# A change to a kernel

A Trainium2 kernel in raw Bass. Each change is traced through the code before it is run; then its result is given, and at the end why.

## The inputs

From the reference program:

~~~python
kernel_name = 'mk_metaformer_d2_conv_nchw256_7f2a2e'
~~~

The reference program's inputs, by name, type and shape:

~~~text
x: float32 [2, 256, 48, 48]
L0_conv_w_qkv: float32 [768, 256]
L0_conv_w_lepe: float32 [256, 1, 3, 3]
L0_conv_b_lepe: float32 [256]
L0_conv_w_proj: float32 [256, 256]
L0_conv_b_proj: float32 [256]
L0_ffn_Wr: float32 [256, 8]
L0_ffn_br: float32 [8]
L0_ffn_ln_g: float32 [8, 256]
L0_ffn_ln_b: float32 [8, 256]
L0_ffn_W1: float32 [8, 256, 1024]
L0_ffn_b1: float32 [8, 1024]
L0_ffn_W2: float32 [8, 1024, 256]
L0_ffn_b2: float32 [8, 256]
L1_conv_Wq: float32 [256, 256]
L1_conv_Wk: float32 [256, 256]
L1_conv_Wv: float32 [256, 256]
L1_conv_Wout: float32 [256, 768]
L1_conv_bout: float32 [256]
L1_ffn_router_w: float32 [8, 256]
L1_ffn_w1: float32 [8, 256, 256]
L1_ffn_b1: float32 [8, 256]
L1_ffn_w2: float32 [8, 256, 256]
L1_ffn_b2: float32 [8, 256]
~~~

## The kernel

This version passes the check below. Parts that the changes do not touch are left out, as marked.

~~~python
from contextlib import ExitStack
import concourse.bass as bass
from concourse import mybir
F32 = mybir.dt.float32
F16 = mybir.dt.float16
ALU = mybir.AluOpType
ACT = mybir.ActivationFunctionType
AX = mybir.AxisListType
ds = bass.ds
P = 128
B, C, HW = 2, 256, 48
N = HW * HW
T = B * N
CT = C // P
HEADS, HD = 8, 32
CH = 8 * HW
NCH = T // CH
QC = N // CH
KT = N // P
TT = T // P
SUB = CH // P
PAIRS = B * HEADS // 2
SCALE = float(HD) ** -0.5
E = 8
# ... lines 25 to 29 left out
    def sem(self, name):
        self.n += 1
        self.phase.append(self.nc.alloc_semaphore(name=f"{name}_{self.n}"))
        return self.phase[-1]
# ... lines 34 to 46 left out
        for sem in self.phase:
            self.nc.release_semaphore(sem)
        self.phase.clear()
    def sb(self, ctx, name, shape, dt=F32):
        self.n += 1
        return ctx.enter_context(self.nc.sbuf_tensor(f"{name}_{self.n}", shape, dt))
    def ps(self, ctx, name, shape, dt=F32):
# ... lines 54 to 61 left out
def layer_norm(core, src, hi, lo, ones, eps_tile, keep32=None, add_back=False, one=None):
# ... lines 63 to 143 left out
        loaded = [core.sem("loaded") for _ in pairs]
# ... lines 145 to 160 left out
def project(core, xh, xl, wqk, wv, qk_dram, v_dram, v_cm, sigmoid, k_tok=None):
# ... lines 162 to 164 left out
    with ExitStack() as ctx:
# ... lines 166 to 189 left out
        def _(pe):
            with pe.Fori(0, NCH) as c:
                chunk = ds(c * CH, CH)
                for m in range(4):
                    pe.wait_ge(lo_ready, 4 * c + 1)
                    for k in range(CT):
                        w = ds((m * CT + k) * P, P)
                        mm = split_matmul(pe, qk_ps[:, m, 0:CH], wqk_hi[:, w], wqk_lo[:, w],
                                          xh[:, k, chunk], xl[:, k, chunk], k == 0, k == CT - 1)
                    mm.then_inc(qk_made, 1)
                if v_cm is not None:
                    for m in range(CT):
                        pe.wait_ge(vcm_taken, 2 * c + 1)
                        for k in range(CT):
                            mm = split_matmul(pe, v_ps[:, m, 0:CH], wv_hi[:, k, m * P:(m + 1) * P],
# ... lines 205 to 207 left out
                if k_tok is not None:
                    for t in range(SUB):
                        pe.wait_ge(kt_gated, 2 * c + 1)
                        out = v_ps[:, t // 2, (t % 2) * C:(t % 2 + 1) * C].rearrange("p (m c) -> p m c", m=CT)
                        tok = ds(c * CH + t * P, P)
                        for k in range(CT):
                            half = [w[:].rearrange("p (m k c) -> p m k c", k=CT, c=P)[:, CT:2 * CT, k, :] for w in (wqk_hi, wqk_lo)]
                            pe.matmul(out, xh[:, k, tok], half[0], start=k == 0, stop=False)
                            pe.matmul(out, xl[:, k, tok], half[0], start=False, stop=False)
                            mm = pe.matmul(out, xh[:, k, tok], half[1], start=False, stop=k == CT - 1)
                        mm.then_inc(kt_made, 1)
                for t in range(SUB):
                    pe.wait_ge(vt_taken, 2 * c + 1)
                    out = vt_ps[:, t // 2, (t % 2) * C:(t % 2 + 1) * C]
                    tok = ds(c * CH + t * P, P)
                    for k in range(CT):
                        pe.matmul(out, xh[:, k, tok], wv_hi[:, k, :], start=k == 0, stop=False)
                        pe.matmul(out, xl[:, k, tok], wv_hi[:, k, :], start=False, stop=False)
                        mm = pe.matmul(out, xh[:, k, tok], wv_lo[:, k, :], start=False, stop=k == CT - 1)
                    mm.then_inc(vt_made, 1)
        @block.scalar
        def _(act):
            with act.Fori(0, NCH // 2) as i:
                for b in range(2):
# ... lines 232 to 235 left out
                    for m in range(4):
                        act.wait_ge(qk_made, 4 * c + m + 2)
                        if sigmoid:
                            act.activation(gate[:, b, m], qk_ps[:, m, 0:CH], ACT.Sigmoid).then_inc(gated, 1)
                            act.wait_ge(gated, 4 * c + m + 2)
                            act.activation(hi[:, b, m], gate[:, b, m], ACT.Copy).then_inc(hi_ready, 1)
                        else:
                            act.activation(hi[:, b, m], qk_ps[:, m, 0:CH], ACT.Copy).then_inc(hi_ready, 1)
                    if v_cm is not None:
                        for m in range(CT):
                            act.wait_ge(vcm_made, 2 * c + m + 2)
                            act.activation(v_cm[:, m, ds(c * CH, CH)], v_ps[:, m, 0:CH],
                                           ACT.Copy).then_inc(vcm_taken, 1)
                    if k_tok is not None:
# ... lines 250 to 255 left out
                        act.activation(k_tok[0][:, ds(c * SUB, SUB), :], k_gate[:, b], ACT.Copy).then_inc(kt_hi, 1)
# ... lines 257 to 260 left out
        def _(dve):
            with dve.Fori(0, NCH // 2) as i:
                for b in range(2):
# ... lines 264 to 273 left out
                    if sigmoid:
                        dve.wait_ge(vt_taken, 2 * c + 2 + 1)
                        dve.tensor_tensor(v_sq[:], v_tok[:, b], v_tok[:, b], ALU.mult).then_inc(v_squared, 1)
                        dve.wait_ge(v_squared, c + 2)
                        dve.tensor_reduce(v_ss[:], v_sq[:].rearrange("p t (h d) -> p t h d", h=HEADS), AX.X,
# ... lines 279 to 282 left out
                        dve.reciprocal(v_inv[:], v_guard[:]).then_inc(v_inverted, 1)
                        dve.wait_ge(v_inverted, c + 2)
                        heads = v_tok[:, b].rearrange("p t (h d) -> p (t h) d", h=HEADS)
                        dve.tensor_tensor(heads, heads,
                                          v_inv[:].rearrange("p t h -> p (t h)").unsqueeze(2).broadcast_to([P, SUB * HEADS, HD]),
                                          ALU.mult).then_inc(v_ready, 1)
        @block.gpsimd
        def _(pool):
            if k_tok is not None:
                with pool.Fori(0, NCH // 2) as i:
                    for b in range(2):
                        c = 2 * i + b
                        pool.wait_ge(kt_hi, c + 2)
                        pool.tensor_tensor(k_tok[1][:, ds(c * SUB, SUB), :], k_gate[:, b],
                                           k_tok[0][:, ds(c * SUB, SUB), :], ALU.subtract).then_inc(kt_lo, 1)
        @block.sync
        def _(sp):
            with sp.Fori(0, NCH // 2) as i:
                for b in range(2):
                    c = 2 * i + b
                    chunk = ds(c * CH, CH)
                    sp.wait_ge(hi_ready, 4 * c + 4 + 1)
                    sp.dma_start(qk_dram[0, :, chunk].rearrange("(m p) t -> p m t", p=P), hi[:, b]).then_inc(hi_stored[b], 16)
                    sp.wait_ge(lo_ready, 4 * c + 4 + 1)
                    sp.dma_start(qk_dram[1, :, chunk].rearrange("(m p) t -> p m t", p=P), lo[:, b]).then_inc(lo_stored[b], 16)
                    if sigmoid:
                        sp.wait_ge(v_ready, c + 2)
                    else:
                        sp.wait_ge(vt_taken, 2 * c + 2 + 1)
                    sp.dma_start(v_dram[chunk, :].rearrange("(t p) c -> p t c", p=P), v_tok[:, b]).then_inc(v_stored[b], 16)
# ... lines 313 to 319 stand in the diff
        ks = [core.sb(ctx, "ks", [PADK, 2, N], F16) for _ in range(2)]
        vs = [core.sb(ctx, "vs", [P, KT, 2 * HD]) for _ in range(2)]
        prob = core.sb(ctx, "prob", [P, 3, 2, CH])
# ... lines 323 to 329 stand in the diff
        s_ps = [core.ps(ctx, "s_ps", [P, 2, 512]) for _ in range(2)]
# ... lines 331 to 346 stand in the diff
                tok = ds(g % B * N, N)
                for h in range(2):
                    row = (g // B * 4 + 2 * b + h) * HD
# ... lines 350 to 363 stand in the diff
                place_max(g, 1)
                sp.wait_ge(valued, (2 * g + 1) * UNITS + 1)
                load(g + 1, 0)
                place_max(g + 1, 0)
                sp.wait_ge(valued, (2 * g + 2) * UNITS + 1)
                load(g + 1, 1)
# ... lines 370 to 459 stand in the diff
                dve.wait_ge(turned, pair + 1)
                dve.tensor_reduce(row_max[:], part_max[:], AX.X, ALU.max).then_inc(row_ready, 1)
# ... lines 462 to 493 stand in the diff
            steps = 2 * len(centre)
            for g in range(GROUPS):
                tile, img = g // B, g % B
                base = g * steps
                image = v_cm[:, tile, img * N:(img + 1) * N].rearrange("p (y x) -> p y x", y=HW)
                total = tap_sum[:].rearrange("p (y x) -> p y x", y=HW)
                single = tap_one[:].rearrange("p (y x) -> p y x", y=HW)
                for n, (dy, dx) in enumerate(centre):
# ... lines 502 to 504 left out
                    tap = w_tap[:, tile, 3 * (dy + 1) + dx + 1:3 * (dy + 1) + dx + 2]
                    tap = tap.unsqueeze(2).broadcast_to([P, y1 - y0, x1 - x0])
                    if n == 0:
                        pool.wait_ge(tap_added, g + 1)
                        pool.tensor_tensor(total, shifted, tap, ALU.mult).then_inc(tap_step, 1)
                        pool.wait_ge(tap_step, base + 2)
                        pool.tensor_tensor(total, total, b_tap[:, tile:tile + 1].unsqueeze(2).broadcast_to([P, HW, HW]),
                                           ALU.add).then_inc(tap_step, 1)
                        continue
                    pool.wait_ge(tap_step, base + 2 * n + 1)
                    pool.tensor_tensor(single[:, y0:y1, x0:x1], shifted, tap, ALU.mult).then_inc(tap_step, 1)
                    pool.wait_ge(tap_step, base + 2 * n + 2)
                    pool.tensor_tensor(total[:, y0:y1, x0:x1], total[:, y0:y1, x0:x1],
                                       single[:, y0:y1, x0:x1], ALU.add).then_inc(tap_step, 1)
                pool.wait_ge(tap_step, base + steps + 1)
                pool.wait_ge(out_done, 2 * QC * (g + 1) + 1)
                part = out_cm[:, g * N:(g + 1) * N]
                pool.tensor_tensor(part, part, tap_sum[:], ALU.add).then_inc(tap_added, 1)
def window_parts(w):
    parts = {}
    for delta in range(-(QC - 1), QC):
        for sub in range(SUB):
            first, last = sub * P // HW, (sub * P + P - 1) // HW
# ... lines 528 to 541 left out
    for kt in range(KT):
# ... lines 543 to 547 left out
def window_norms(core, qk_dram, k_tok, masks, mask_dram, head_sum_dram, rden):
# ... lines 549 to 551 left out
    ROWS = len(WINDOWS) * HEADS
    W = len(WINDOWS)
    with ExitStack() as ctx:
# ... lines 555 to 557 left out
        weighed = core.sb(ctx, "weighed", [P, 3, CH])
        den = core.sb(ctx, "den", [ROWS, CH])
        box_ps = core.ps(ctx, "box_ps", [P, 6, 512])
        den_ps = core.ps(ctx, "den_ps", [P, 2, 512])
        const_in, cleared, boxed, multiplied, summed, guarded, inverted, q_whole = (
            core.sem(n) for n in ("const_in", "cleared", "boxed", "multiplied", "summed", "guarded", "inverted", "q_whole"))
# ... lines 564 to 566 left out
        def _(sp):
            sp.dma_start(masks[:], mask_dram).then_inc(const_in, 16)
            sp.dma_start(head_sum[:], head_sum_dram).then_inc(const_in, 16)
            with sp.Fori(0, NCH) as c:
                for m in range(CT):
                    sp.wait_ge(q_whole, CT * c + 1)
                    for half in range(2):
                        sp.dma_start(q_half[:, m, half], qk_dram[half, m * P:(m + 1) * P, ds(c * CH, CH)]).then_inc(q_in[m], 16)
        @block.tensor
        def _(pe):
# ... lines 577 to 582 left out
            for image in range(B):
                for qc in range(QC):
                    c = image * QC + qc
                    for m in range(CT):
                        for w in range(W):
                            pe.wait_ge(multiplied, CT * W * c + 1)
                            steps = [s for s in window_steps(qc) if w in s[2]]
                            for n, (kt, key, _) in enumerate(steps):
                                r0, r1 = parts[w][key] if n else (0, CH // HW)
                                cols = slice(r0 * HW, r1 * HW)
                                for half in range(2):
                                    mm = pe.matmul(box_ps[:, m * W + w, cols],
# ... lines 595 to 624 left out
def window_attention(core, qk_dram, v_dram, masks, o_dram):
    nc = core.nc
    W = len(WINDOWS)
# ... lines 628 to 641 left out
    RING = 4
    mine = {who: [m for m in range(M) if on_pool[m] == who] for who in (False, True)}
    with ExitStack() as ctx:
        qs = [core.sb(ctx, "qs", [3 * HD, 2, N], F16) for _ in range(2)]
# ... lines 646 to 650 left out
        s_ps = [core.ps(ctx, "s_ps", [P, 2, 512]) for _ in range(2)]
        acc_ps = core.ps(ctx, "acc_ps", [P, W, 512])
        scored, copied, masked_dve, masked_pool, valued, taken = (
            core.sem(n) for n in ("scored", "copied", "masked_dve", "masked_pool", "valued", "taken"))
        masked = {False: masked_dve, True: masked_pool}
        stored = [core.sem("stored") for _ in WINDOWS]
        loaded = [core.sem("loaded") for _ in range(2)]
# ... lines 658 to 692 left out
            def scores(pair, n, b):
                qc, kt, _, _ = plan[n]
                pe.wait_ge(copied, pair * S + (n - 1 if n >= 2 else 0) + 1)
                for h in range(2):
                    mm = pe.matmul(s_ps[n % 2][:, h, 0:CH], ks[b][:, h, kt * P:(kt + 1) * P],
                                   qs[b][:, h, qc * CH:(qc + 1) * CH], start=True, stop=True)
                mm.then_inc(scored, 1)
            def values(pair, b):
                scores(pair, 0, b)
                scores(pair, 1, b)
                for m, (n, w) in enumerate(items):
                    qc, kt, _, hit = plan[n]
                    if w == hit[0] and n + 2 < S:
                        scores(pair, n + 2, b)
                    cols = slice(rows[m][0] * HW, rows[m][1] * HW)
                    who, index = on_pool[m], mine[on_pool[m]].index(m)
                    if first_of[m]:
                        pe.wait_ge(taken, W * (pair * QC + qc) + 1)
                    pe.wait_ge(masked[who], pair * len(mine[who]) + index + 2)
                    for h in range(2):
                        mm = pe.matmul(acc_ps[lane(w) + h * HD:lane(w) + (h + 1) * HD, w, cols],
                                       vs[b][:, kt, h * HD:(h + 1) * HD],
                                       kept[who][:, index % RING, h, cols], start=first_of[m], stop=last_of[m])
                    mm.then_inc(valued, 1)
# ... lines 717 to 723 left out
                def take(qc):
                    for w in range(W):
                        act.wait_ge(stored[w], 16 * (pair * QC + qc) + 1)
                        final = [m for m, (n, v) in enumerate(items) if v == w and plan[n][0] == qc][-1]
                        act.wait_ge(valued, pair * M + final + 2)
                        lanes = slice(lane(w), lane(w) + 2 * HD)
                        act.activation(result[lanes, w], acc_ps[lanes, w, 0:CH], ACT.Copy).then_inc(taken, 1)
# ... lines 731 to 756 left out
def project_out(core, x_cm, weight, bias, tiles, o_cm=None, o_dram=None, rden=None, spread=None):
# ... lines 758 to 763 left out
        made, added, spreaded, scaled = (core.sem(n) for n in ("made", "added", "spreaded", "scaled"))
# ... lines 765 to 813 left out
        small = [P, TT]
        logits, work, hot1, hot2, prob = (core.sb(ctx, n, big) for n in ("logits", "work", "hot1", "hot2", "prob"))
        top, index, total, rest = (core.sb(ctx, n, small) for n in ("top", "index", "total", "rest"))
        l_ps = core.ps(ctx, "l_ps", [P, 512])
        made, step, exped = core.sem("made"), core.sem("step"), core.sem("exped")
# ... lines 819 to 871 left out
def experts(core, x_cm, xh, xl, comb, w1, b1, w2, b2, hidden, ident, one, ln_g=None, ln_b=None):
    nc = core.nc
    MT = hidden // P
    HR = 4
    w1_v = w1.rearrange("e (k p) h -> e p k h", p=P)
    w2_v = w2.rearrange("e (k p) c -> e p k c", p=P)
    with ExitStack() as outer:
        acc = core.sb(outer, "acc", [P, TT, C])
        with ExitStack() as ctx:
# ... lines 881 to 942 left out
            def _(pe):
                if norm:
                    pe.wait_ge(small_in, 48 + 1)
                with pe.Fori(0, E // 2) as i:
                    for b in range(2):
                        e = 2 * i + b
                        if norm:
                            pe.wait_ge(w_in, 32 * (e + 1) + 1)
                            pe.wait_ge(bias_ready, e + 1)
                            for m in range(MT):
                                for k in range(CT):
                                    mm = pe.matmul(bias_ps[:, m:m + 1], w1_in[:, k, m * P:(m + 1) * P],
                                                   b_all[:, ds(e, 1), k], start=k == 0, stop=k == CT - 1)
                            mm.then_inc(bias_made, 1)
                        with pe.Fori(0, NCH // 2) as j:
                            pe.wait_ge(split, 4 * (e + 1) + 1)
                            for s in range(2):
                                c = e * NCH + 2 * j + s
                                chunk = ds((2 * j + s) * CH, CH)
                                for m in range(MT):
                                    pe.wait_ge(h_ready, 2 * MT * (e * (NCH // 2) + j) + 1) if s * MT + m < HR else \
                                        pe.wait_ge(h_ready, c * MT + m + 1 - HR + 1)
                                    for k in range(CT):
                                        mm = split_matmul(pe, h_ps[:, m % HR, 0:CH] if MT >= HR else h_ps[:, s * MT + m, 0:CH],
# ... lines 967 to 969 left out
                            for s in range(2):
                                c = e * NCH + 2 * j + s
                                pe.wait_ge(h_split, (c + 1) * MT + 1)
                                for t in range(SUB):
                                    pe.wait_ge(y_taken, c * SUB + 1)
                                    tok = slice(t * P, (t + 1) * P)
                                    for m in range(MT):
                                        pe.matmul(y_ps[:, t, 0:C], hh[:, s, m, tok], w2s[b][0][:, m, :], start=m == 0, stop=False)
                                        pe.matmul(y_ps[:, t, 0:C], hl[:, s, m, tok], w2s[b][0][:, m, :], start=False, stop=False)
                                        mm = pe.matmul(y_ps[:, t, 0:C], hh[:, s, m, tok], w2s[b][1][:, m, :],
# ... lines 980 to 1037 left out
def add_tokens(core, x_cm, acc, ident):
    nc = core.nc
    with ExitStack() as ctx:
        stage = core.sb(ctx, "stage", [P, 2, SUB, C])
        t_ps = core.ps(ctx, "t_ps", [P, 2, CT, 512])
        staged, turned, added = core.sem("staged"), core.sem("turned"), core.sem("added")
        block = ctx.enter_context(core.block())
        @block.scalar
        def _(act):
            with act.Fori(0, NCH // 2) as i:
                for b in range(2):
                    act.wait_ge(turned, 2 * i + 1)
                    act.activation(stage[:, b], acc[:, ds((2 * i + b) * SUB, SUB), :], ACT.Copy).then_inc(staged, 1)
        @block.tensor
        def _(pe):
            with pe.Fori(0, NCH // 2) as i:
                for b in range(2):
                    pe.wait_ge(staged, 2 * i + b + 2)
                    pe.wait_ge(added, 2 * i + 1)
                    for t in range(SUB):
                        for k in range(CT):
                            mm = pe.transpose(t_ps[:, b, k, t * P:(t + 1) * P], stage[:, b, t, k * P:(k + 1) * P], ident[:])
                    mm.then_inc(turned, 1)
        @block.vector
        def _(dve):
            with dve.Fori(0, NCH // 2) as i:
                for b in range(2):
                    dve.wait_ge(turned, 2 * i + b + 2)
                    x = x_cm[:, :, ds((2 * i + b) * CH, CH)]
                    dve.tensor_tensor(x, t_ps[:, b, :, 0:CH], x, ALU.add).then_inc(added, 1)
def metaformer(nc, ins, out):
    with ExitStack() as keep:
        core = Core(nc, keep)
        qk_dram = nc.dram_tensor("qk_scratch", [2, 2 * C, T], F16, kind="Internal").ap()
        v_dram = nc.dram_tensor("v_scratch", [T, C], F32, kind="Internal").ap()
# ... lines 1073 to 1075 left out
        ones32 = core.sb(keep, "ones32", [P, HD])
        ident = core.sb(keep, "ident", [P, P])
        iota = core.sb(keep, "iota", [P, E])
        eps5, eps6 = core.sb(keep, "eps5", [P, 1]), core.sb(keep, "eps6", [P, 1])
        small = {}
# ... lines 1081 to 1083 left out
        loaded, const_set, ident_zero = core.sem("loaded"), core.sem("const_set"), core.sem("ident_zero")
        with core.block() as block:
            @block.sync
            def _(sp):
                for b in range(B):
                    for k in range(CT):
                        sp.dma_start(x_cm[:, k, b * N:(b + 1) * N], ins["x"][b, k * P:(k + 1) * P, :]).then_inc(loaded, 16)
                for name, src in (("b_proj", "L0_conv_b_proj"), ("b_out", "L1_conv_bout"), ("b_tap", "L0_conv_b_lepe")):
                    sp.dma_start(small[name][:], ins[src]).then_inc(loaded, 16)
                sp.dma_start(small["w_tap"][:], ins["L0_conv_w_lepe"]).then_inc(loaded, 16)
                sp.dma_start(small["br"][:], ins["L0_ffn_br"].broadcast_to([P, E])).then_inc(loaded, 16)
                sp.wait_ge(loaded, 16 * 9 + 1)
            @block.gpsimd
            def _(pool):
                pool.memset(ones[:], 1.0 / C).then_inc(const_set, 1)
                pool.memset(ones32[:], 1.0).then_inc(const_set, 1)
                pool.memset(eps5[:], 1e-5).then_inc(const_set, 1)
                pool.memset(eps6[:], 1e-6).then_inc(const_set, 1)
                pool.memset(ident[:], 0.0).then_inc(ident_zero, 1)
                pool.wait_ge(ident_zero, 1 + 1)
                pool.affine_select(out=ident[:], in_=ident[:], compare_op=ALU.not_equal, fill=1.0, base=0,
                                   pattern=[[-1, P]], channel_multiplier=1).then_inc(const_set, 1)
                pool.iota(iota[:], pattern=[[1, E]], base=0, channel_multiplier=0,
                          allow_small_or_imprecise_dtypes=True).then_inc(const_set, 1)
        core.end_phase()
        with ExitStack() as ctx:
            v_cm = core.sb(ctx, "v_cm", [P, CT, T])
            with ExitStack() as proj:
                xh, xl = core.sb(proj, "xh", [P, CT, T], F16), core.sb(proj, "xl", [P, CT, T], F16)
                wqk = [core.sb(proj, "wqk", [P, 4 * CT * P], F16) for _ in range(2)]
                wv = [core.sb(proj, "wv", [P, CT, C], F16) for _ in range(2)]
                split_weights(core, [(ins["w_qk0"], wqk[0][:], wqk[1][:]), (ins["w_v0"], wv[0][:], wv[1][:])])
                core.end_phase()
                layer_norm(core, x_cm, xh, xl, ones, eps6)
                core.end_phase()
# ... lines 1119 to 1125 stand in the diff
            core.end_phase()
            project_out(core, x_cm, weight, small["b_proj"], CT, o_cm=out_cm[:].rearrange("p (k t) -> p k t", k=CT))
            core.end_phase()
        with ExitStack() as ctx:
            comb = core.sb(ctx, "comb", [P, TT, E])
            xh, xl = core.sb(ctx, "xh", [P, CT, T], F16), core.sb(ctx, "xl", [P, CT, T], F16)
            with ExitStack() as inner:
                t32 = core.sb(inner, "t32", [P, CT, T])
                wr = [core.sb(inner, "wr", [P, CT, E], F16) for _ in range(2)]
                split_weights(core, [(ins["w_r0"], wr[0][:], wr[1][:])])
                core.end_phase()
                layer_norm(core, x_cm, xh, xl, ones, eps5, keep32=t32, one=ones32[:, 0:1])
                core.end_phase()
                route(core, xh, xl, wr, small["br"][:], comb, iota)
# ... lines 1140 to 1142 left out
            experts(core, x_cm, xh, xl, comb, ins["L0_ffn_W1"], ins["L0_ffn_b1"], ins["L0_ffn_W2"], ins["L0_ffn_b2"],
                    1024, ident, ones32[:, 0:1], ins["L0_ffn_ln_g"], ins["L0_ffn_ln_b"])
        with ExitStack() as ctx:
            k_tok = [core.sb(ctx, "k_tok", [P, TT, C], F16) for _ in range(2)]
            with ExitStack() as proj:
# ... lines 1148 to 1150 left out
                split_weights(core, [(ins["w_qk1"], wqk[0][:], wqk[1][:]), (ins["w_v1"], wv[0][:], wv[1][:])])
# ... lines 1152 to 1154 left out
                project(core, xh, xl, wqk, wv, qk_dram, v_dram, None, sigmoid=True, k_tok=k_tok)
                core.end_phase()
            rden = core.sb(ctx, "rden", [P, T])
            with ExitStack() as windows:
                masks = core.sb(windows, "masks", [P, len(window_slots()), CH], F16)
                window_norms(core, qk_dram, k_tok, masks, ins["masks"], ins["head_sum"], rden)
# ... lines 1161 to 1166 left out
            spread = core.sb(ctx, "spread", [P, 3 * CT, P])
            load_weight(core, spread, ins["head_spread"])
            core.end_phase()
            project_out(core, x_cm, weight, small["b_out"], 3 * CT, o_dram=o_dram.rearrange("w c t -> (w c) t"),
                        rden=rden, spread=spread)
# ... lines 1172 to 1186 left out
        with core.block() as block:
            @block.sync
            def _(sp):
                for b in range(B):
                    for k in range(CT):
                        sp.dma_start(out[b, k * P:(k + 1) * P, :], x_cm[:, k, b * N:(b + 1) * N]).then_inc(stored, 16)
                sp.wait_ge(stored, 64 + 1)
def load_weight(core, dst, src):
    loaded = core.sem("weight_loaded")
    with core.block() as block:
        @block.sync
        def _(sp):
            sp.dma_start(dst[:], src).then_inc(loaded, 16)
            sp.wait_ge(loaded, 16 + 1)
def window_masks(np):
    tiles = []
    for w in WINDOWS:
        for delta, sub in window_parts(w):
            key = sub * P + np.arange(P)
            query = np.arange(CH)
# ... lines 1207 to 1209 left out
            tiles.append(seen.astype(np.float16))
    return np.ascontiguousarray(np.stack(tiles, 1))
def kernel(**inputs):
    import numpy as np
    import concourse.bacc as bacc
    from concourse.bass_utils import run_bass_kernel_spmd as run
    a = {k: np.asarray(v) for k, v in inputs.items()}
    def tiled(w):
        return np.ascontiguousarray(w.reshape(-1, P, w.shape[1]).transpose(1, 0, 2))
    def by_channel(v):
        return np.ascontiguousarray(np.moveaxis(v.reshape(*v.shape[:-1], -1, P), -1, 0))
    def by_tile(q, k):
        both = np.concatenate([q, k], 1).reshape(CT, P, 4, P)
        return np.ascontiguousarray(both.transpose(1, 2, 0, 3).reshape(P, 4 * CT * P))
    head_sum = np.zeros((P, 3 * CT, 3 * HEADS), np.float32)
    for k in range(3 * CT):
        for p in range(P):
# ... lines 1227 to 1232 stand in the diff
        "x": a["x"].reshape(B, C, N),
        "w_qk0": by_tile(q0, k0), "w_v0": tiled(v0),
        "w_proj": tiled(a["L0_conv_w_proj"].T), "L0_conv_b_proj": by_channel(a["L0_conv_b_proj"]),
        "L0_conv_w_lepe": tiled(a["L0_conv_w_lepe"].reshape(C, 9)), "L0_conv_b_lepe": by_channel(a["L0_conv_b_lepe"]),
        "w_r0": tiled(a["L0_ffn_Wr"]), "L0_ffn_br": a["L0_ffn_br"].reshape(1, E),
# ... lines 1238 to 1243 stand in the diff
                 "L1_ffn_w1", "L1_ffn_b1", "L1_ffn_w2", "L1_ffn_b2"):
        arrays[name] = by_channel(a[name]) if name.endswith(("ln_g", "ln_b", "b1")) else a[name]
    arrays = {k: np.ascontiguousarray(v) for k, v in arrays.items()}
    nc = bacc.Bacc("TRN2", target_bir_lowering=False, num_devices=1)
    ins = {k: nc.dram_tensor(f"in_{k}", v.shape, mybir.dt.from_np(v.dtype), kind="ExternalInput").ap()
           for k, v in arrays.items()}
    out = nc.dram_tensor("out", [B, C, N], F32, kind="ExternalOutput").ap()
    metaformer(nc, ins, out)
    r = run(nc, [{f"in_{k}": v for k, v in arrays.items()}], core_ids=[0])
    return r.results[0]["out"].reshape(B, C, HW, HW)
~~~

## The check

Each version is built for the chip and then run in the instruction-level simulator with its race detector on. The run must end, and the outputs must be finite and agree with the reference within bounds. A version can fail by a data race, a semaphore race, a deadlock, NaN or inf, wrong values, a read of memory that it has not written, or a refusal by the build. The simulator fills memory that was never written with NaN and refuses most reads of bytes that still belong to an earlier tile.

## Change 1, to the kernel above

~~~diff
--- before.py
+++ after.py
@@ -313,7 +313,13 @@
             for b in range(2):
                 for s in (hi_stored[b], lo_stored[b], v_stored[b]):
                     sp.wait_ge(s, 16 * (NCH // 2) + 1)
-def softmax_attention(core, qk_dram, v_dram, v_cm, w_tap, b_tap, out_cm, ones32, ident):
+def max_schedule(qc):
+    if qc == 0:
+        return 0, 0, 0, [0] * 6 + [1] * 12
+    if qc == QC - 1:
+        return 96, 1, 14, [2, 1] * 4 + [0] * 10
+    return 12 + 21 * (qc - 1), (qc - 1) // 2, (4 + 7 * (qc - 1)) % KT, [2 if kt % 6 == 5 else 1 for kt in range(KT)]
+def softmax_attention(core, qk_dram, v_dram, v_cm, w_tap, b_tap, out_cm, ident, den_ones_dram, den_spread_dram):
     nc = core.nc
     with ExitStack() as ctx:
         qs = [core.sb(ctx, "qs", [PADK, 2, N], F16) for _ in range(2)]
@@ -323,7 +329,9 @@
         part_max = core.sb(ctx, "part_max", [P, 2, KT, 3])
         row_max = core.sb(ctx, "row_max", [P, 2, KT])
         neg_max = core.sb(ctx, "neg_max", [2 * KT, P], F16)
-        summed = core.sb(ctx, "summed", [P, CH])
+        den_ones = core.sb(ctx, "den_ones", [P, QC, HD])
+        den_spread = core.sb(ctx, "den_spread", [P, 2, QC, P])
+        den = core.sb(ctx, "den", [P, CH])
         rden = core.sb(ctx, "rden", [P, CH])
         tap_sum = core.sb(ctx, "tap_sum", [P, N])
         tap_one = core.sb(ctx, "tap_one", [P, N])
@@ -331,16 +339,21 @@
         m_ps = core.ps(ctx, "m_ps", [P, 2, 512])
         acc_ps = core.ps(ctx, "acc_ps", [P, 512])
         t_ps = core.ps(ctx, "t_ps", [P, 512])
-        names = ("ones_set", "scored", "weighed", "valued", "acc_done", "acc_taken", "inverted", "out_done",
-                 "m_scored", "m_taken", "row_ready", "turned", "neg_ready", "tap_step", "tap_added")
-        (ones_set, scored, weighed, valued, acc_done, acc_taken, inverted, out_done,
-         m_scored, m_taken, row_ready, turned, neg_ready, tap_step, tap_added) = (core.sem(n) for n in names)
-        loaded = [core.sem("loaded") for _ in range(2)]
+        names = ("const_in", "ones_set", "scored", "weighed", "valued", "acc_taken", "den_taken", "inverted", "spreaded",
+                 "out_done", "m_scored", "m_taken", "row_ready", "turned", "neg_ready", "tap_step", "tap_added")
+        (const_in, ones_set, scored, weighed, valued, acc_taken, den_taken, inverted, spreaded,
+         out_done, m_scored, m_taken, row_ready, turned, neg_ready, tap_step, tap_added) = (core.sem(n) for n in names)
+        head0_in = [core.sem("head0_in") for _ in range(2)]
+        rest_in = [core.sem("rest_in") for _ in range(2)]
         max_placed = [core.sem("max_placed") for _ in range(2)]
         block = ctx.enter_context(core.block())
         UNITS = QC * KT
         GROUPS = PAIRS // 2
-        LOADS = 16 * 13
+        HEAD0, REST = 16 * 6, 16 * 7
+        def upto(g, k, each, more):
+            return g * (2 * each) + (k * each + more + 1)
+        def halves(b):
+            return (0, 64) if b == 0 else (64, 0)
         @block.sync
         def _(sp):
             def load(g, b):
@@ -350,14 +363,16 @@
                     for dst, first, order in ((qs[b], 0, (0, 0, 1)), (ks[b], C, (0, 1, 0))):
                         for part, half in enumerate(order):
                             sp.dma_start(dst[part * HD:(part + 1) * HD, h, :],
-                                         qk_dram[half, ds(first + row, HD), tok]).then_inc(loaded[b], 16)
+                                         qk_dram[half, ds(first + row, HD), tok]).then_inc((head0_in if h == 0 else rest_in)[b], 16)
                 sp.dma_start(vs[b][:], v_dram[tok, ds((g // B * 4 + 2 * b) * HD, 2 * HD)].rearrange(
-                    "(t p) c -> p t c", p=P)).then_inc(loaded[b], 16)
+                    "(t p) c -> p t c", p=P)).then_inc(rest_in[b], 16)
             def place_max(g, b):
                 sp.wait_ge(neg_ready, 2 * g + b + 2)
                 for h in range(2):
                     sp.dma_start(qs[b][3 * HD:PADK, h, :], neg_max[h * KT:(h + 1) * KT, :]).then_inc(max_placed[b], 16)
             load(0, 0)
+            sp.dma_start(den_ones[:], den_ones_dram).then_inc(const_in, 16)
+            sp.dma_start(den_spread[:], den_spread_dram).then_inc(const_in, 16)
             load(0, 1)
             place_max(0, 0)
             with sp.Fori(0, GROUPS - 1) as g:
@@ -370,90 +385,146 @@
             place_max(GROUPS - 1, 1)
         @block.tensor
         def _(pe):
-            def scores(pair, qc, b, kt, opening=False):
-                base = pair * UNITS + qc * KT
-                pe.wait_ge(weighed, (base if opening else base + kt - 1) + 1)
+            def scores(g, k, qc, b, kt):
+                if not (isinstance(g, int) and g == k == qc == 0 and kt < 2):
+                    pe.wait_ge(weighed, upto(g, k, UNITS, qc * KT + kt - 1))
                 for h in range(2):
                     mm = pe.matmul(s_ps[kt % 2][:, h, 0:CH], ks[b][:, h, kt * P:(kt + 1) * P],
-                                   qs[b][:, h, ds(qc * CH, CH)], start=True, stop=True)
+                                   qs[b][:, h, qc * CH:(qc + 1) * CH], start=True, stop=True)
                 mm.then_inc(scored, 1)
-            def max_scores(pair, qc, b, kt):
-                h, sub, third = kt // 9, kt % 9 // 3, kt % 3
-                pe.wait_ge(m_taken, pair * UNITS + qc * KT + kt + 1)
+            def max_products(banks, b, h, tile, third):
                 for j in range(2):
-                    mm = pe.matmul(m_ps[:, j, 0:CH], qs[b][0:3 * HD, h, ds((qc * SUB + sub) * P, P)],
+                    mm = pe.matmul(banks[:, j, 0:CH], qs[b][0:3 * HD, h, ds(tile * P, P)],
                                    ks[b][0:3 * HD, h, (2 * third + j) * CH:(2 * third + j + 1) * CH],
                                    start=True, stop=True)
                 mm.then_inc(m_scored, 1)
-            def values(pair, qc, b, kt):
+            def values(g, qc, b, kt):
                 if kt == 0:
-                    pe.wait_ge(acc_taken, pair * QC + qc + 1)
-                pe.wait_ge(weighed, pair * UNITS + qc * KT + kt + 2)
-                num, den = (0, 64) if b == 0 else (64, 0)
+                    pe.wait_ge(acc_taken, upto(g, b, QC, qc))
+                    if qc == 0:
+                        pe.wait_ge(den_taken, upto(g, b, 1, 0))
+                pe.wait_ge(weighed, upto(g, b, UNITS, qc * KT + kt + 1))
+                num, low = halves(b)
                 for h in range(2):
                     pe.matmul(acc_ps[num + h * HD:num + (h + 1) * HD, 0:CH], vs[b][:, kt, h * HD:(h + 1) * HD],
                               prob[:, kt % 3, h], start=kt == 0, stop=kt == KT - 1)
                 for h in range(2):
-                    mm = pe.matmul(acc_ps[den + h * HD:den + (h + 1) * HD, 0:CH], ones32[:],
-                                   prob[:, kt % 3, h], start=kt == 0, stop=kt == KT - 1)
+                    mm = pe.matmul(acc_ps[low + h * HD:low + (h + 1) * HD, 0:CH], den_ones[:, qc],
+                                   prob[:, kt % 3, h], start=qc == 0 and kt == 0, stop=qc == QC - 1 and kt == KT - 1)
                 mm.then_inc(valued, 1)
-            def chunk_steps(pair, qc, b, closing, next_too):
-                for kt in range(KT):
-                    if kt < KT - 1:
-                        scores(pair, qc, b, kt + 1)
-                    elif not closing:
-                        scores(pair, qc + 1, b, 0)
-                    if next_too:
-                        max_scores(pair + 1, qc, 1 - b, kt)
-                    values(pair, qc, b, kt)
-            def turn_max(pair):
-                pe.wait_ge(row_ready, pair + 2)
-                pe.wait_ge(neg_ready, pair + 1)
+            def spread(g, k, b, qc):
+                pe.wait_ge(inverted, upto(g, k, 1, 1))
+                pe.wait_ge(out_done, upto(g, k, QC, qc))
+                pe.wait_ge(neg_ready, upto(g, k, 1, 2))
+                pe.matmul(t_ps[:, 0:CH], den_spread[:, b, qc], rden[:], start=True, stop=True).then_inc(spreaded, 1)
+            def turn_max(g, k):
+                pe.wait_ge(row_ready, upto(g, k, 1, 1))
+                pe.wait_ge(neg_ready, upto(g, k, 1, 0))
                 pe.matmul(t_ps[0:2 * KT, 0:P], row_max[:].rearrange("p h t -> p (h t)"), ident[:],
                           start=True, stop=True).then_inc(turned, 1)
-            def second_pass(g, b, next_too):
-                pair = 2 * g + b
-                if next_too:
-                    pe.wait_ge(loaded[1 - b], LOADS * (g + b + 1) + 1)
-                pe.wait_ge(max_placed[b], 32 * (g + 1) + 1)
-                scores(pair, 0, b, 0, opening=True)
-                with pe.Fori(0, QC - 1) as qc:
-                    chunk_steps(pair, qc, b, False, next_too)
-                chunk_steps(pair, QC - 1, b, True, next_too)
-                if next_too:
-                    turn_max(pair + 1)
-            pe.wait_ge(ones_set, 2 + 1)
-            pe.wait_ge(loaded[0], LOADS + 1)
-            with pe.Fori(0, QC) as qc:
-                for kt in range(KT):
-                    max_scores(0, qc, 0, kt)
-            turn_max(0)
-            with pe.Fori(0, GROUPS - 1) as g:
-                second_pass(g, 0, True)
-                second_pass(g, 1, True)
-            second_pass(GROUPS - 1, 0, True)
-            second_pass(GROUPS - 1, 1, False)
+            def second_pass(g, b, first, last):
+                for qc in range(QC):
+                    before, h, tile, counts = max_schedule(qc)
+                    step = 0
+                    for kt in range(KT):
+                        if kt < KT - 1:
+                            scores(g, b, qc, b, kt + 1)
+                        elif qc < QC - 1:
+                            scores(g, b, qc + 1, b, 0)
+                        elif not last:
+                            pe.wait_ge(max_placed[1 - b], 32 * g + (32 * (b + (b == 0)) + 1))
+                            scores(g, b + 1, 0, 1 - b, 0)
+                        for turn in range(2):
+                            if turn == 1:
+                                values(g, qc, b, kt)
+                            if not last and turn < counts[kt]:
+                                if step == 0 and qc == 0:
+                                    pe.wait_ge(head0_in[1 - b], HEAD0 * (g + 1 + b) + 1)
+                                if step == 0 and qc == 3:
+                                    pe.wait_ge(rest_in[1 - b], REST * (g + 1 + b) + 1)
+                                pe.wait_ge(m_taken, upto(g, b + 1, UNITS, before + step))
+                                max_products(m_ps, 1 - b, h, tile + step // 3, step % 3)
+                                step += 1
+                        if kt == (3 if qc == QC - 1 else 9) and not first:
+                            spread(g, b - 1, 1 - b, qc)
+                        if kt == 9 and qc == QC - 1 and not last:
+                            pe.wait_ge(out_done, upto(g, b, QC, 0) if not first else 1)
+                            turn_max(g, b + 1)
+            pe.wait_ge(const_in, 32 + 1)
+            pe.wait_ge(ones_set, 4 + 1)
+            pe.wait_ge(head0_in[0], HEAD0 + 1)
+            banks = (m_ps, s_ps[0], s_ps[1])
+            for third in range(3):
+                max_products(banks[third], 0, 0, 0, third)
+            for h in range(2):
+                if h == 1:
+                    pe.wait_ge(rest_in[0], REST + 1)
+                with pe.Fori(1 - h, KT) as tile:
+                    for third in range(3):
+                        pe.wait_ge(m_taken, 3 * (h * KT + tile) + third - 1)
+                        max_products(banks[third], 0, h, tile, third)
+            turn_max(0, 0)
+            pe.wait_ge(max_placed[0], 32 + 1)
+            scores(0, 0, 0, 0, 0)
+            second_pass(0, 0, True, False)
+            second_pass(0, 1, False, False)
+            with pe.Fori(1, GROUPS - 1) as g:
+                second_pass(g, 0, False, False)
+                second_pass(g, 1, False, False)
+            second_pass(GROUPS - 1, 0, False, False)
+            second_pass(GROUPS - 1, 1, False, True)
+            for qc in range(QC):
+                pe.wait_ge(inverted, PAIRS + 1)
+                pe.wait_ge(out_done, (PAIRS - 1) * QC + qc + 1)
+                pe.matmul(t_ps[:, 0:CH], den_spread[:, 1, qc], rden[:], start=True, stop=True).then_inc(spreaded, 1)
         @block.scalar
         def _(act):
-            def weigh(chunk):
-                for kt in range(KT):
-                    act.wait_ge(scored, chunk * KT + kt + 2)
-                    if not (isinstance(chunk, int) and kt < 3):
-                        act.wait_ge(valued, chunk * KT + kt - 2 + 1)
-                    act.activation(prob[:, kt % 3], s_ps[kt % 2][:, :, 0:CH], ACT.Exp, scale=SCALE).then_inc(weighed, 1)
-            weigh(0)
-            with act.Fori(1, PAIRS * QC) as chunk:
-                weigh(chunk)
+            def weigh(chunk, kt):
+                act.wait_ge(scored, chunk * KT + kt + 2)
+                if not (isinstance(chunk, int) and chunk == 0 and kt < 3):
+                    act.wait_ge(valued, chunk * KT + kt - 1)
+                act.activation(prob[:, kt % 3], s_ps[kt % 2][:, :, 0:CH], ACT.Exp, scale=SCALE).then_inc(weighed, 1)
+            def take(g, b, qc):
+                num, low = halves(b)
+                act.wait_ge(valued, ((2 * g + b) * QC + qc + 1) * KT + 1)
+                act.activation(out_cm[num:num + 64, ds(g * N + qc * CH, CH)], acc_ps[num:num + 64, 0:CH],
+                               ACT.Copy).then_inc(acc_taken, 1)
+            def take_den(g, b):
+                num, low = halves(b)
+                act.wait_ge(inverted, 2 * g + b + 1)
+                act.activation(den[low:low + 64, :], acc_ps[low:low + 64, 0:CH], ACT.Copy).then_inc(den_taken, 1)
+            def pair_steps(g, b, last):
+                chunk = (2 * g + b) * QC
+                with act.Fori(0, QC - 1) as qc:
+                    weigh(chunk + qc + 1, 0)
+                    take(g, b, qc)
+                    for kt in range(1, KT):
+                        weigh(chunk + qc + 1, kt)
+                if not last:
+                    weigh(chunk + QC, 0)
+                take(g, b, QC - 1)
+                take_den(g, b)
+                if not last:
+                    for kt in range(1, KT):
+                        weigh(chunk + QC, kt)
+            for kt in range(KT):
+                weigh(0, kt)
+            with act.Fori(0, GROUPS - 1) as g:
+                pair_steps(g, 0, False)
+                pair_steps(g, 1, False)
+            pair_steps(GROUPS - 1, 0, False)
+            pair_steps(GROUPS - 1, 1, True)
         @block.vector
         def _(dve):
             for b in range(2):
                 dve.memset(ks[b][3 * HD:PADK, :, :], 1.0).then_inc(ones_set, 1)
-            def max_steps(pair, qc):
-                for kt in range(KT):
-                    h, sub, third = kt // 9, kt % 9 // 3, kt % 3
-                    dve.wait_ge(m_scored, pair * UNITS + qc * KT + kt + 2)
-                    dve.tensor_reduce(part_max[:, h, ds(qc * SUB + sub, 1), third:third + 1],
-                                      m_ps[:, :, 0:CH], AX.XY, ALU.max).then_inc(m_taken, 1)
+            dve.memset(rden[:], 0.0).then_inc(ones_set, 1)
+            dve.memset(den[:], 1.0).then_inc(ones_set, 1)
+            dve.wait_ge(ones_set, 4 + 1)
+            def maximum(banks, count, h, tile, third):
+                dve.wait_ge(m_scored, count + 1)
+                dve.tensor_reduce(part_max[:, h, ds(tile, 1), third:third + 1], banks[:, :, 0:CH], AX.XY,
+                                  ALU.max).then_inc(m_taken, 1)
             def max_rows(g, b):
                 pair = 2 * g + b
                 dve.wait_ge(m_taken, (pair + 1) * UNITS + 1)
@@ -462,32 +533,48 @@
                 dve.wait_ge(turned, pair + 2)
                 dve.wait_ge(max_placed[1 - b], 32 * (g + b) + 1)
                 dve.tensor_scalar(neg_max[:], t_ps[0:2 * KT, 0:P], -1.0, None, ALU.mult).then_inc(neg_ready, 1)
-            def finish_chunk(g, qc, b):
-                index = (2 * g + b) * QC + qc
-                num, den = (0, 64) if b == 0 else (64, 0)
-                dve.wait_ge(valued, index * KT + KT + 1)
-                dve.wait_ge(out_done, index + 1)
-                dve.tensor_copy(summed[:], acc_ps[:, 0:CH]).then_inc(acc_taken, 1)
-                dve.wait_ge(acc_taken, index + 2)
-                dve.reciprocal(rden[num:num + 64, :], summed[den:den + 64, :]).then_inc(inverted, 1)
-                dve.wait_ge(inverted, index + 2)
-                dve.tensor_tensor(out_cm[num:num + 64, ds(g * N + qc * CH, CH)], summed[num:num + 64, :],
-                                  rden[num:num + 64, :], ALU.mult).then_inc(out_done, 1)
-            def pair_steps(g, b, next_too):
-                with dve.Fori(0, QC) as qc:
-                    if next_too:
-                        max_steps(2 * g + b + 1, qc)
-                    finish_chunk(g, qc, b)
-                if next_too:
+            def invert(g, b):
+                num, low = halves(b)
+                dve.wait_ge(den_taken, 2 * g + b + 2)
+                dve.wait_ge(spreaded, (2 * g + b) * QC + 1)
+                dve.reciprocal(rden[low:low + 64, :], den[low:low + 64, :]).then_inc(inverted, 1)
+            def divide(g, b, qc):
+                num, low = halves(b)
+                dve.wait_ge(spreaded, upto(g, b, QC, qc + 1))
+                dve.wait_ge(acc_taken, upto(g, b, QC, qc + 1))
+                part = out_cm[num:num + 64, ds(g * N + qc * CH, CH)]
+                dve.tensor_tensor(part, part, t_ps[num:num + 64, 0:CH], ALU.mult).then_inc(out_done, 1)
+            def pair_steps(g, b, first, last):
+                before_g = g - 1 + b
+                if not first:
+                    invert(before_g, 1 - b)
+                for qc in range(QC):
+                    before, h, tile, counts = max_schedule(qc)
+                    step = 0
+                    for kt in range(KT):
+                        for _ in range(0 if last else counts[kt]):
+                            maximum(m_ps, upto(g, b + 1, UNITS, before + step), h, tile + step // 3, step % 3)
+                            step += 1
+                        if kt == (3 if qc == QC - 1 else 9) and not first:
+                            divide(before_g, 1 - b, qc)
+                if not last:
                     max_rows(g + b, 1 - b)
-            with dve.Fori(0, QC) as qc:
-                max_steps(0, qc)
+            banks = (m_ps, s_ps[0], s_ps[1])
+            for h in range(2):
+                with dve.Fori(0, KT) as tile:
+                    for third in range(3):
+                        maximum(banks[third], 3 * (h * KT + tile) + third + 1, h, tile, third)
             max_rows(0, 0)
-            with dve.Fori(0, GROUPS - 1) as g:
-                pair_steps(g, 0, True)
-                pair_steps(g, 1, True)
-            pair_steps(GROUPS - 1, 0, True)
-            pair_steps(GROUPS - 1, 1, False)
+            pair_steps(0, 0, True, False)
+            pair_steps(0, 1, False, False)
+            with dve.Fori(1, GROUPS - 1) as g:
+                pair_steps(g, 0, False, False)
+                pair_steps(g, 1, False, False)
+            pair_steps(GROUPS - 1, 0, False, False)
+            pair_steps(GROUPS - 1, 1, False, True)
+            invert(GROUPS - 1, 1)
+            for qc in range(QC):
+                divide(GROUPS - 1, 1, qc)
         @block.gpsimd
         def _(pool):
             centre = [(0, 0)] + [(dy, dx) for dy in (-1, 0, 1) for dx in (-1, 0, 1) if (dy, dx) != (0, 0)]
@@ -1119,7 +1206,8 @@
                 project(core, xh, xl, wqk, wv, qk_dram, v_dram, v_cm, sigmoid=False)
                 core.end_phase()
             out_cm = core.sb(ctx, "out_cm", [P, CT * T])
-            softmax_attention(core, qk_dram, v_dram, v_cm, small["w_tap"], small["b_tap"], out_cm, ones32, ident)
+            softmax_attention(core, qk_dram, v_dram, v_cm, small["w_tap"], small["b_tap"], out_cm, ident,
+                              ins["den_ones"], ins["den_spread"])
             core.end_phase()
             weight = core.sb(ctx, "w_proj", [P, CT, C])
             load_weight(core, weight, ins["w_proj"])
@@ -1227,6 +1315,13 @@
             head_sum[p, k, (k * P + p) // HD] = 1.0
     head_spread = np.zeros((P, 3 * CT, P), np.float32)
     head_spread[:3 * HEADS] = head_sum.transpose(2, 1, 0)
+    den_ones = np.zeros((P, QC, HD), np.float32)
+    den_spread = np.zeros((P, 2, QC, P), np.float32)
+    for qc in range(QC):
+        den_ones[:, qc, qc] = 1.0
+        for b in range(2):
+            for h in range(2):
+                den_spread[64 * (1 - b) + h * HD + qc, b, qc, 64 * b + h * HD:64 * b + (h + 1) * HD] = 1.0
     qkv = a["L0_conv_w_qkv"].reshape(HEADS, 3, HD, C)
     q0, k0, v0 = (qkv[:, i].reshape(C, C).T for i in range(3))
     arrays = {
@@ -1238,6 +1333,7 @@
         "w_qk1": by_tile(a["L1_conv_Wq"].T, a["L1_conv_Wk"].T), "w_v1": tiled(a["L1_conv_Wv"].T),
         "w_out": tiled(a["L1_conv_Wout"].T), "L1_conv_bout": by_channel(a["L1_conv_bout"]),
         "w_r1": tiled(a["L1_ffn_router_w"].T),
+        "den_ones": den_ones, "den_spread": den_spread,
         "masks": window_masks(np), "head_sum": head_sum, "head_spread": head_spread,
     }
     for name in ("L0_ffn_ln_g", "L0_ffn_ln_b", "L0_ffn_W1", "L0_ffn_b1", "L0_ffn_W2", "L0_ffn_b2",
~~~

### Trace

1. The hunks in order.
 - `max_schedule(qc)` is new; the signature of `softmax_attention` takes `ident, den_ones_dram, den_spread_dram`.
 - SBUF: `summed` goes; `den_ones` [P,6,32], `den_spread` [P,2,6,P] and `den` [P,384] arrive.
 - Semaphores: `const_in`, `den_taken`, `spreaded`, and `head0_in`/`rest_in` in place of `loaded`; helpers `upto` and `halves`.
 - SP: loads split over two semaphores, plus two constant loads.
 - PE: the first max pass rotates over `m_ps, s_ps[0], s_ps[1]`; the denominators accumulate over all six `qc` in `acc_ps`; `spread` goes into `t_ps`; the `qc` loop inside a pair is flattened.
 - ACT: takes numerators into `out_cm` and denominators into `den`.
 - DVE: `invert`, `divide`, two more memsets.
 - Host: call arguments and the arrays `den_ones`, `den_spread`.

2. Constants: HW=48, N=2304, T=4608, CH=384, NCH=12, QC=6, KT=18, UNITS=108, PAIRS=8, GROUPS=4. Waits carry +1 everywhere, as in `qk_made, 4*c+m+2`, so a value is one plus the count. `upto(g,k,each,more)` is the count (2g+k)*each+more, plus one.

3. `max_schedule`: does it cover 108 steps once? qc 0: 12 steps, h 0, tiles 0-3. qc 1: before 12, 21 steps, tiles 4-10. qc 2: before 33, tiles 11-17. qc 3: before 54, h 1, tiles 0-6. qc 4: before 75, tiles 7-13. qc 5: before 96, tiles 14-17, counts 12. The total is 108, and `maximum` on DVE follows the same order.

4. Loads: six for h 0 (96), six plus `vs` for the rest (112). `HEAD0 * (g + 1 + b) + 1` for 1-b asks for g+1 loads when b=0 and g+2 when b=1, which is right. `rest_in` is waited at qc 3, before h 1 and before the next pair's `vs`. Closed.

5. First pass: product n=3*(h*KT+tile)+third waits `m_taken` at n-1, count n-2, so product n-3 is reduced and its bank free. Tile 1 third 0: n=3, wait 2, count 1. For h=1 tile 0: n=54, wait 53. `turn_max(0,0)` waits `row_ready`, which follows all 108 reductions, so the unguarded `scores` into `s_ps[0]` and `s_ps[1]` come after. Closed.

6. Space: `qs`,`ks` 36864; `out_cm`, `v_cm`, `x_cm` 110592; `vs`, `prob`, `tap_sum`, `tap_one` 36864; `den_ones` 768, `den_spread` 6144, `den` and `rden` 3072, the max tiles 832. That is 195136 bytes plus small constants, well below about 208 KiB. PSUM: 4+2+1+1 = 8 banks.

7. Accumulation in `acc_ps`. With b=0, numerators take partitions 0-63 and denominators 64-127. The numerator restarts at each qc with `start=kt == 0`; does that clear the open denominator group? The Trainium skill's PSUM page gives the cleared region as bank × written 32-partition quadrants; quadrants 0,1 and 2,3 are disjoint. The denominator starts only at `qc == 0 and kt == 0`. When b flips, `den_taken` is waited at qc 0. Closed.

8. Denominator values. `den_ones[:, qc, qc] = 1.0` on zeros of shape (P, 6, 32). The matmul `acc_ps[low+h*HD:...]` with `den_ones[:, qc]` adds the sum over keys to row qc of its quadrant and adds 0 to the other 31 rows. At qc 0, kt 0 it overwrites all 32 rows, so rows 1-31 start at 0. After qc 5, rows 0-5 hold sums; do rows 6-31 hold anything but 0? No column from 6 up is ever set, so they hold exactly 0.

9. ACT: `act.activation(den[low:low + 64, :], acc_ps[low:low + 64, 0:CH], ACT.Copy)` copies all 64 rows. The memset `den[:]` = 1.0 is overwritten there, so it does not shield rows 6-31 and 38-63 of the half.

10. DVE: `dve.reciprocal(rden[low:low + 64, :], den[low:low + 64, :])` covers the same 64 rows, with no guard. For pair 0, low=64: partitions 70-95 and 102-127 take 1/0 = inf.

11. PE: `pe.matmul(t_ps[:, 0:CH], den_spread[:, b, qc], rden[:], ...)` contracts over all 128 partitions. `den_spread` is 0 on rows 70-95, and 0 × inf is NaN, in every output column. `divide` multiplies `part` by `t_ps[num:num+64]`, so `out_cm` becomes NaN for every head. Does a slice leave those rows out? `rden[:]` is the whole tile, so nothing does. This is met at the first `invert(0, 0)`, opening pair 1 on DVE.

12. Slot order around this: `invert` waits `den_taken` 2 for pair 0; ACT issues `take_den` after `weigh(6, 0)`, whose scores PE issued at kt 17 of qc 5. PE `spread` at kt 9 waits `inverted` 2, `out_done` 1, `neg_ready` 3, the last from pair 1's `max_rows`, done before the scores. DVE places `divide` at the same kt, after the same steps. No cycle; pair 1 reaches the spread.

13. `max_placed[1 - b], 32 * g + (32 * (b + (b == 0)) + 1)`: b=0 gives 32g+33, right for (g,1). b=1 gives 32g+33 too, but `scores(g, 2, 0, 0, 0)` reads `qs[0]` rows 3*HD up for group g+1, whose placements end at 32(g+2)+1 = 32g+65. For g=0 the wait is 33 and 65 is needed; `place_max(1, 0)` is not ordered with that read. No other wait closes it: `turn_max` precedes the placement, and `weighed` says nothing of the DMA. This is a data race, first met at kt 17 of qc 5 of pair 1.

14. Remaining places: `take` waits `valued` at the chunk's end and `divide` waits `acc_taken`, so `out_cm` is ordered. `invert` waits earlier `spreaded`, `take_den` waits `inverted`; `rden` and `den` are ordered. The `rden` memset to 0 covers the other half before the first spread. `divide` has one PSUM input, and starts at 0 or 64 are equal on both sides. GpSimd waits `out_done` 2*QC*(g+1)+1, all 12 divides of the group.

15. Ranking: the reciprocal of the zero rows is certain on every schedule and comes at the start of pair 1, with NaN in `t_ps` by its first spread. The under-counted `max_placed` comes at the end of pair 1, almost six chunks later. The forecast is inf, then NaN, with a data race as the alternative if the run is not stopped by the non-finite values first.

Verdict before the run: it produces NaN or inf (chance of passing: 3 in 100).

### Result

The version produced NaN or inf.

~~~text
NonfiniteError: rden_96 has 19968 nonfinite elements, 40.625%
~~~

## Trying a fix

Steps 8 and 10 hold: 26 unset denominator rows in each of two quadrants give 52 × 384 = 19968 infinities, 40.625% of `rden_96`. A repair must fill them with positive sums, harmless under the zero weights in `den_spread`. Step 13's short `max_placed` wait is mended too.

~~~diff
--- before.py
+++ after.py
@@ -433,5 +433,5 @@
                             scores(g, b, qc + 1, b, 0)
                         elif not last:
-                            pe.wait_ge(max_placed[1 - b], 32 * g + (32 * (b + (b == 0)) + 1))
+                            pe.wait_ge(max_placed[1 - b], 32 * g + (32 * (b + 1) + 1))
                             scores(g, b + 1, 0, 1 - b, 0)
                         for turn in range(2):
@@ -1318,4 +1318,5 @@
     den_ones = np.zeros((P, QC, HD), np.float32)
     den_spread = np.zeros((P, 2, QC, P), np.float32)
+    den_ones[:, 0, QC:] = 1.0
     for qc in range(QC):
         den_ones[:, qc, qc] = 1.0
~~~

Rows 6-31 of each denominator quadrant now repeat chunk 0's positive sum, so every reciprocal is finite and its zero weight in `den_spread` removes it. The placement wait becomes 32g+65 for b=1; SP reaches that placement after pair 2g's values and the next `neg_ready`, both ahead of the wait, so no cycle appears. No space or count is added. The remaining risk is a later fault hidden by the early stop. Chance of passing: 87 in 100.

The patched version passed the check.

The run confirms that the two edits together pass; it was made in the simulator, not on a chip, and neither edit was run alone, so the wait's necessity is not proven. The patch cures the fault, since no zero reaches the reciprocal, and gives up nothing of the change. "A repair must fill them with positive sums" is too strong: any value there whose reciprocal is finite, such as a floor applied before the reciprocal, would do.

## Why change 1 failed

The deciding rule, a reciprocal of exact zero is non-finite, comes from arithmetic and the message. Before the change `ones32[:]` was the stationary operand, so all 32 rows of each denominator quadrant held a positive sum.

For the second fault, a wait on a DMA's semaphore for its data has to count that DMA's full increment. The wait used before the change, `32 * (g + 1) + 1` on `max_placed[b]`, did so for each pair.

On a chip the harm is likely, not run: `spread` contracts all 128 rows of `rden[:]`, and 0 × inf is NaN in every output column that `divide` uses.

The trace in hindsight. The forecast was right in its first choice. Steps 8 to 10 hold and decided it.

Step 6 rests in part on left-out lines, since the allocation of `x_cm` is not printed.

Step 13's second fault stands in the failing code: for b=1 the wait gives 32g+33 where 32g+65 is needed. The patched version does not have it: `32 * g + (32 * (b + 1) + 1)` gives 32g+65. The first run stopped at `rden`, so that race was never reported, and no run had the short wait with finite denominators. The failing run settles only the order, the non-finite value first.

To carry over. When a reduction matmul with a one-hot stationary operand packs sums into a few rows of a quadrant, check what the unused rows hold before a whole-block reciprocal. A zero coefficient in the later contraction does not remove an inf.
